# A change to a kernel

A Trainium2 kernel in raw Bass. Each change is traced through the code before it is run; then its result is given, and at the end why.

## The inputs

From the reference program:

~~~python
kernel_name = 'mk_decoder_preln_d1_seqx_r8_6f096d'
~~~

The reference program's inputs, by name, type and shape:

~~~text
x: float32 [4, 256, 256]
ctx_1024: float32 [4, 256, 128]
L0_attn_attn_norm_w: float32 [256]
L0_attn_ffn_norm_w: float32 [256]
L0_attn_qkv_w: float32 [768, 256]
L0_attn_o_w: float32 [256, 256]
L0_attn_ffn_up_w: float32 [1024, 256]
L0_attn_ffn_down_w: float32 [256, 512]
L0_xattn_Wq: float32 [128, 128]
L0_xattn_bq: float32 [128]
L0_xattn_Wk: float32 [128, 128]
L0_xattn_bk: float32 [128]
L0_ffn_w_gate: float32 [1024, 256]
L0_ffn_w_up: float32 [1024, 256]
L0_ffn_w_down: float32 [256, 1024]
~~~

## The kernel

This version passes the check below. Parts that the changes do not touch are left out, as marked.

~~~python
from contextlib import ExitStack
import numpy as np
import concourse.bass as bass
from concourse import mybir
F32 = mybir.dt.float32
BF16 = mybir.dt.bfloat16
I16 = mybir.dt.int16
ALU = mybir.AluOpType
ACT = mybir.ActivationFunctionType
AX = mybir.AxisListType
P = 128
B, S, H = 4, 256, 256
CTX = 128
TOK = B * S
TILES = TOK // P
# ... lines 16 to 21 stand in the diff
FC = FF // P
EPS = 1e-5
QMIN = 1e-5
QMAX = 127.0
ROUND = 1.5 * 2.0**23
WORD = 0x4000
ROUND_WORD = ROUND + WORD
MASKED = -1e30
TERNARY = [("qkv", HC, 3 * H), ("o", HC, H), ("down", IC, H), ("gate", HC, FF), ("up", HC, FF), ("down2", FC, H)]
STAGE_SLOTS = 2
STAGE_COLS = 2048
R = 2
VR = 3
STAGES = {
# ... lines 36 to 41 left out
    "project_qkv": ("pe", 0.65, ["z_turned"], []),
    "rope": ("dve", 1.33, ["project_qkv"], [("rope_add", R)]),
    "v_out": ("act", 0.35, ["project_qkv"], [("v_write", R)]),
    "rope_add": ("pool", 1.38, ["rope"], [("turn_qk", R)]),
    "v_write": ("sp", 0.8, ["v_out"], []),
# ... lines 47 to 60 stand in the diff
    "turn_c": ("pe", 0.1, ["quant_c"], []),
    "c_turned": ("act", 0.25, ["turn_c"], [("project_o", R)]),
    "project_o": ("pe", 0.22, ["c_turned"], []),
    "add_o": ("dve", 0.39, ["project_o", "scale_c", "centre1"], []),
    "square": ("act", 0.38, ["add_o"], []),
    "rstd2": ("pool", 1.5, ["square"], []),
    "turn_h": ("pe", 0.22, ["add_o"], []),
# ... lines 68 to 120 left out
    "store": ("sp", 0.7, ["add_out"], []),
}
FIRST_NEEDS = {"project_qkv": [("qkv_clip", 0), ("qkv_clip", 1)],
               "scale_c": [("weight_scale", 1)], "scale_a": [("weight_scale", 2)],
               "scale_f": [("weight_scale", 4)], "scale_q": [("weight_scale", 5)],
               "project_o": [("weight_out", 0)], "ffn_down": [("weight_out", 1)],
               "gate_0": [("weight_out", 3)], "ffn_down2": [("weight_out", 4)], "ffn_gate": [("fold", 0)],
               "weigh1": [("loaded", "first")], "turn_z": [("loaded", "first")], "rope": [("loaded", "rope")],
               "scores": [("loaded", "mask"), ("mask_k", 0)], "spread_v": [("clear", 0)], "rotate": [("loaded", "had")],
               "half_paired": [("weight_out", 4)]}
WARM_UP = 14
# ... lines 132 to 138 stand in the diff
               "turn_u_0": ["u_copied"], "turn_u_1": ["u_paired"],
               "hadamard_0": ["half_copied"], "hadamard_1": ["half_paired"], "ffn_down2": ["add_out"],
               "weight_sum": ["weight_scale"], "context_qk": ["context_bias", "context_bias"],
               "energy": ["energy_sum"]}
LAST_EMPTIES = {readers[k]: (name, k) for name, readers in EMPTIED_BY.items() for k in range(len(readers))
                if readers[k] not in ("context", "gated", "add_down", "weight_scale", "context_bias",
                                      "energy_sum")}
GROUPS = [(0, 1), (1, 4), (4, TILES)]
def group_of(t):
    return next(i for i, (first, after_last) in enumerate(GROUPS) if t < after_last)
TILE_LAG = 5.25
WEIGHT_RANK = [33.5, 59, -1, 32, -2.5, 161.5]
CONTEXT_RANK = -8
URGENT = {"stats1": 78, "weigh1": 24.5, "centre1": -214, "quant_z": -6, "turn_z": -71.5, "z_turned": -39,
          "project_qkv": 161, "rope": -2.5, "rope_add": 2, "v_write": 5.5, "spread_v": 199, "qk_turned": -19,
          "mask_k": 7.5, "scores": 123, "shift": 9.5, "exp": -18, "turn_p": 124.5, "p_turned": 106.5,
          "apply_p": -27, "context": -76.5, "quant_c": 26.5, "turn_c": -214, "c_turned": 2,
          "project_o": 40.5, "add_o": 6, "square": -11, "rstd2": -39.5, "turn_h": -5, "h_turned": -22,
# ... lines 157 to 167 left out
TABLE_LOAD = 1.3
TABLE_RANK = 620.0
def table_of(name):
    return "exp" if name in ("exp", "energy_exp") else "silu" if name.startswith("silu") else None
# ... lines 172 to 178 stand in the diff
    for k, (name, (engine, cost, needs, readers)) in enumerate(STAGES.items()):
        if name in EMPTIED_BY:
            last = set(EMPTIED_BY[name])
            readers = readers + [x for s in last.union(*(STAGES[l][2] for l in last)) - {name}
                                 if name in STAGES[s][2] or s in last for x in STAGES[s][3]]
        for t in range(TILES) if name != "mask_k" else (0,):
# ... lines 185 to 187 left out
    for t in range(TILES):
        i = group_of(t)
        nodes["stats1", t][2].append(("loaded", f"tokens{i}"))
        nodes["centre1", t][2].append(("rstd1", i))
        nodes["quant_z", t][2].append(("scale1", i))
        nodes["rope", t][2].append(("scale_z", i))
        nodes["v_out", t][2].append(("scale_z", i))
        nodes["mix", t][2].extend(("att_turned", 2 * (t // 2) + i) for i in range(2))
    for i, (first, after_last) in enumerate(GROUPS):
        n, rank = after_last - first, TILE_LAG * first
        nodes["norm1", i] = ("pool", 0.6 + 0.15 * n, [("stats1", t) for t in range(first, after_last)],
                             rank + URGENT.get("norm1", 0))
        nodes["rstd1", i] = ("pool", 1.1 + 0.2 * n, [("norm1", i)], rank + URGENT.get("rstd1", 0))
        nodes["scale1", i] = ("dve", 0.75, [("norm1", i)] + [("weigh1", t) for t in range(first, after_last)],
                              rank + URGENT.get("scale1", 0))
        nodes["scale_z", i] = ("pool", 0.26, [("scale1", i), ("weight_scale", 0)],
                               rank + URGENT.get("scale_z", 0))
    nodes["spread_k", 0] = ("sp", 0.01, [("qk_turned", 0)], nodes["spread_k", 0][3])
# ... lines 206 to 212 stand in the diff
    for c in range(HC):
        nodes["qkv_round", c] = ("dve", 0.45, [("weight_scale", 0)], WEIGHT_RANK[0])
        nodes["qkv_out", c] = ("act", 0.70, [("qkv_round", c)], WEIGHT_RANK[0])
        nodes["qkv_clip", c] = ("dve", 0.30, [("qkv_out", c)], WEIGHT_RANK[0])
    for i, (_, c, m) in enumerate(TERNARY):
        rank, n = WEIGHT_RANK[i], c * m / 1000
        if i < STAGE_SLOTS:
            free = [("loaded", f"weight{2 * i}")]
        else:
            j = i - STAGE_SLOTS
            free = [("weight_load", j)]
            nodes["weight_load", j] = ("sp", 0.7, [("weight_out", j - 1)] if j else [("qkv_out", 1)], rank)
        nodes["weight_abs", i] = ("act", 0.22 + (0.83 * n if i else 0.65), free, rank)
# ... lines 226 to 244 stand in the diff
    nodes = graph()
    order = {e: [] for e in ("pe", "act", "dve", "pool", "sp")}
    held = [(None, 0)] * BANKS
    taken = {}
    free_at = dict.fromkeys(order, 0.0) | FREE_AT
    end = {("loaded", what): time for what, time in LOADED.items()}
# ... lines 251 to 253 left out
    while any(waiting.values()):
        for e in order:
# ... lines 256 to 258 left out
            for node in waiting[e].items():
                _, _, after, rank = nodes[node]
# ... lines 261 to 263 left out
                if node[0] in EMPTIED_BY:
                    empty = [p for p in held if not p[0] or end.get(p[0], 1e9) <= now]
                    if len(empty) < len(EMPTIED_BY[node[0]]):
# ... lines 267 to 269 left out
                if best is None or (rank, node) < best:
                    best = (rank, node)
            if best:
# ... lines 273 to 282 left out
                for n, reader in enumerate(EMPTIED_BY.get(node[0], [])):
# ... lines 284 to 289 left out
ORDER, TAKEN, PLANNED = plan()
def build(nc, x_in, qkv_w, o_w, down_w, gate_w, upper_w, down2_w, first_in, context_in, rope_in, mask_in, up_in,
          had_in, v_scratch, x_out):
    with ExitStack() as stack:
        def sb(name, shape, dt=F32):
# ... lines 295 to 308 stand in the diff
        had, had256 = had_tables[:, 0:P], had_tables[:, P:].rearrange("p (c m) -> p c m", c=HC)
        ones = sb("ones", [P, P])
        staging = sb("staging", [P, STAGE_SLOTS, STAGE_COLS])
        ternary = [sb(f"w_{n}", [P, c * m], BF16) for n, c, m in TERNARY]
# ... lines 313 to 318 left out
        att = sb("att", [P, 2, S])
        attT = sb("attT", [P, B, HC, S])
# ... lines 321 to 324 left out
        zT = sb("zT", [P, TILES, HC, P], BF16)
        rc = sb("rc", [P, R, 2 * H])
        rs = sb("rs", [P, R, 2 * H])
        rot = sb("rot", [P, R, 2 * H])
# ... lines 329 to 335 stand in the diff
        cT = sb("cT", [P, R, HC, P], BF16)
        junk = sb("junk", [P, H], BF16)
        junk4 = sb("junk4", [P, H], BF16)
        hT = sb("hT", [P, R, HC, P])
        ga = sb("ga", [P, R, INTER])
        aT = sb("aT", [P, R, IC, P], BF16)
        xT = sb("xT", [P, R, HC, P])
        x4T = sb("x4T", [P, R, HC, P])
        fq = sb("fq", [P, R, H])
        fT = sb("fT", [P, R, HC, P], BF16)
# ... lines 346 to 354 left out
        heads = sb("heads", [P, R, 2, NH])
        banks = stack.enter_context(nc.psum_tensor("banks", [P, BANKS, 512], F32))
# ... lines 357 to 364 left out
        dve_step, act_step, pool_step = sem("dve_step"), sem("act_step"), sem("pool_step")
        names = [n for n in STAGES if STAGES[n][0] != "sp" and n not in LAST_EMPTIES]
        names += ["norm1", "rstd1", "scale1", "scale_z", "turn_att"]
        done = {n: sem("done_" + n) for n in names}
# ... lines 369 to 374 left out
        v_spread = [sem(f"v_spread{i}") for i in range(VR)]
        k_spread = [sem(f"k_spread{i}") for i in range(R)]
        stored = sem("stored")
        qkv_part = TERNARY[0][2]
# ... lines 379 to 387 stand in the diff
        def ended(stage, t):
            if stage not in LAST_EMPTIES:
                return done[stage], t + 1
            name, k = LAST_EMPTIES[stage]
# ... lines 392 to 395 left out
        def _(sp):
            def load(dst, src, s):
                sp.dma_start(dst, src).then_inc(s, 16)
            def load_weight(i, src):
                _, c, m = TERNARY[i]
                if i == STAGE_SLOTS:
                    sp.wait_ge(qkv_integer, HC)
                elif i > STAGE_SLOTS:
                    sp.wait_ge(weight_integer, i - STAGE_SLOTS)
                load(staging[:, i % STAGE_SLOTS, 0:c * m].rearrange("p (c m) -> p c m", c=c),
                     src.rearrange("(c p) m -> p c m", p=P), weight_loaded[i])
            def load_tokens(first, last):
                load(xs[:, first:last, :], x_in[first * P:last * P, :].rearrange("(t p) m -> p t m", p=P),
                     x_loaded[GROUPS.index((first, last))])
            load_tokens(*GROUPS[0])
            load(first[:, :], first_in, first_loaded)
# ... lines 412 to 419 left out
            def v_write(t):
                sp.wait_ge(*ended("v_out", t))
                if t == 0:
                    sp.wait_ge(vs_set, 1)
                sp.dma_start(v_scratch[t * P:(t + 1) * P, :],
                             vs[:, t % R].rearrange("p h g d -> p (h g d)")).then_inc(v_written[t % R], 16)
            def spread_v(t):
                sp.wait_ge(v_written[t % R], 16 * (t // R + 1))
                if t < VR:
                    sp.wait_ge(cleared[(0, 1, 3)[t]], 1)
                if t >= VR:
                    sp.wait_ge(done["apply_p"], t - VR + 1)
                w = NH // 4 * (HD + 1)
                for h4 in range(4):
                    sp.dma_start(vd[BT * h4:BT * (h4 + 1), t % VR, :, h4, :],
                                 v_scratch[t * P:(t + 1) * P, w * h4:w * (h4 + 1)].rearrange(
                                     "(j k) m -> k j m", j=JB)).then_inc(v_spread[t % VR], 16)
            def spread_k(t):
                if t == 0:
                    return
                sp.wait_ge(*ended("qk_turned", t))
                if t == 1:
# ... lines 442 to 450 stand in the diff
            sources = [qkv_w, o_w, down_w, gate_w, upper_w, down2_w]
            run = {"v_write": v_write, "spread_v": spread_v, "spread_k": spread_k, "store": store,
                   "weight_load": lambda i: load_weight(i + STAGE_SLOTS, sources[i + STAGE_SLOTS])}
            for name, t in ORDER["sp"]:
                run[name](t)
            sp.wait_ge(stored, 16 * TILES)
        @block.gpsimd
        def _(pool):
            steps = [0]
            def step(ins):
                steps[0] += 1
                ins.then_inc(pool_step, 1)
                pool.wait_ge(pool_step, steps[0])
            g = nc.gpsimd
            g.memset(ones[:, :], 1.0).then_inc(consts_set, 1)
            g.memset(vs[:, :, :, :, HD:HD + 1], 1.0).then_inc(vs_set, 1)
            g.memset(sc[:, :, 40:41], -0.5).then_inc(consts_set, 1)
            pool.wait_ge(consts_set, 2)
            def clear(i):
                out = kd[:, 1] if i == 2 else vd[:, (0, 1, None, 2)[i]]
                g.memset(out, 0.0).then_inc(cleared[i], 1)
            def norm1(i):
                first, after_last = GROUPS[i]
                pool.wait_ge(done["stats1"], after_last)
                half, both, tmp = (sc[:, first:after_last, k] for k in (40, 3, 42))
                step(g.tensor_scalar(tmp, mv[:, first:after_last, 0, 1], 1.0 + EPS, EPS * EPS, ALU.mult, ALU.add))
                g.tensor_tensor(both, tmp, half, ALU.pow).then_inc(done["norm1"], 1)
            def rstd1(i):
                first, after_last = GROUPS[i]
                half, rstd, shift, tmp = (sc[:, first:after_last, k] for k in (40, 0, 12, 43))
# ... lines 481 to 483 left out
                g.tensor_scalar(shift, shift, -1.0, 1.0, ALU.mult, ALU.mult).then_inc(done["rstd1"], 1)
            def scale_z(i):
                first, after_last = GROUPS[i]
# ... lines 487 to 489 left out
                g.tensor_scalar(sc[:, first:after_last, 6], sc[:, first:after_last, 20], wscale[:, 0:1], 1.0 / QMAX,
                                ALU.mult, ALU.mult).then_inc(done["scale_z"], 1)
            def weight_round(i):
# ... lines 493 to 498 left out
            def energy_norm(i):
                free, before = free_of("energy", i)
                pool.wait_ge(free, before + 1)
                g.tensor_scalar(att[:, i % 2, :], att[:, i % 2, :], attm[:, 2, i:i + 1], -1.0 / S,
                                ALU.mult, ALU.add).then_inc(attention_ready, 1)
            def fold(_):
                pool.wait_ge(up_loaded, 16)
                for c in range(HC):
                    last = g.tensor_scalar(upw[:, c, :], upw[:, c, :], norm2w[:, c:c + 1], 1.0, ALU.mult, ALU.mult)
                    last.then_inc(up_ready, 1)
# ... lines 509 to 520 left out
            def dequant(t, at, out, w, stage, unit=1.0):
# ... lines 522 to 524 left out
                return g.tensor_scalar(sc[:, t, out:out + 1], sc[:, t, at:at + 1], wscale[:, w:w + 1], unit,
                                       ALU.mult, ALU.mult)
            def scale_c(t):
                dequant(t, 22, 7, 1, "context").then_inc(done["scale_c"], 1)
# ... lines 529 to 535 left out
            def butterfly(t):
# ... lines 537 to 540 left out
                pairs = ha[:, t % R, :].rearrange("p (g two w) -> p two g w", two=2, w=P)
                out = hb[:, t % R, :].rearrange("p (g two w) -> p two g w", two=2, w=P)
                g.tensor_tensor(out[:, 0], pairs[:, 0], pairs[:, 1], ALU.add).then_inc(done["butterfly"], 1)
                g.tensor_tensor(out[:, 1], pairs[:, 0], pairs[:, 1], ALU.subtract).then_inc(done["butterfly"], 1)
            def rope_add(t):
                pool.wait_ge(*ended("rope", t))
                if t >= R:
                    pool.wait_ge(done["turn_qk"], t - R + 1)
                half = rot[:, t % R, :].rearrange("p (g two d) -> p two g d", two=2, d=HD // 2)
                c = rc[:, t % R, :].rearrange("p (two g d) -> p two g d", two=2, d=HD // 2)
                s = rs[:, t % R, :].rearrange("p (two g d) -> p two g d", two=2, d=HD // 2)
                g.tensor_tensor(half[:, 0], c[:, 0], s[:, 1], ALU.subtract)
                g.tensor_tensor(half[:, 1], c[:, 1], s[:, 0], ALU.add).then_inc(done["rope_add"], 1)
            def rstd2(t):
                pool.wait_ge(done["square"], t + 1)
                step(g.tensor_scalar(sc[:, t, 41:42], sc[:, t, 5:6], 1.0 / H, EPS, ALU.mult, ALU.add))
                g.tensor_tensor(sc[:, t, 4:5], sc[:, t, 41:42], sc[:, t, 40:41], ALU.pow)
                g.tensor_tensor(xs[:, t, :], xs[:, t, :], xhat[:, t, :], ALU.add).then_inc(done["rstd2"], 1)
            def rstd3(t):
                pool.wait_ge(done["add_down"], t + 1)
                step(g.tensor_scalar(sc[:, t, 41:42], mv[:, t, 1, 1:2], EPS, 1.0, ALU.add, ALU.mult))
                g.tensor_tensor(sc[:, t, 1:2], sc[:, t, 41:42], sc[:, t, 40:41], ALU.pow).then_inc(done["rstd3"], 1)
            def rstd4(t):
                pool.wait_ge(done["square4"], t + 1)
                step(g.tensor_scalar(sc[:, t, 41:42], sc[:, t, 14:15], 1.0 / H, EPS, ALU.mult, ALU.add))
                g.tensor_tensor(sc[:, t, 2:3], sc[:, t, 41:42], sc[:, t, 40:41], ALU.pow).then_inc(done["rstd4"], 1)
            run = {"weight_round": weight_round, "scale_z": scale_z, "scale_c": scale_c,
                   "scale_a": scale_a, "scale_f": scale_f, "scale_q": scale_q, "fold": fold, "energy_norm": energy_norm, "quant_z": quant_z,
# ... lines 569 to 574 left out
        def _(act):
            steps = [0]
            def step(ins):
                steps[0] += 1
                ins.then_inc(act_step, 1)
                act.wait_ge(act_step, steps[0])
# ... lines 581 to 600 left out
            def context_bias(i):
                act.wait_ge(context_product, i + 1)
                for k in range(2):
                    a.activation(qkx[:, i, k * 512:(k + 1) * 512], place("context_qk", i, k), ACT.Identity,
                                 bias=bqk[:, i:i + 1]).then_inc(free_of("context_qk", i, k)[0], 1)
            def energy_exp(i):
                act.wait_ge(energy_largest, i + 1)
                if i >= 2:
                    act.wait_ge(done["turn_att"], i - 1)
# ... lines 610 to 613 left out
            def turned(name, t, out, before, integers=False):
# ... lines 615 to 618 left out
                if integers:
                    src = place(made, t).bitcast(I16)[:, 0:out.shape[1] * P].rearrange("p (c m) -> p c m", m=P)
                    ins = a.activation(out, src, ACT.Copy, bias=-float(WORD))
                else:
                    src = place(made, t)[:, 0:out.shape[1] * P].rearrange("p (c m) -> p c m", m=P)
# ... lines 624 to 627 left out
            def v_out(t):
                act.wait_ge(done["project_qkv"], t + 1)
# ... lines 630 to 632 left out
                a.activation(vs[:, t % R, :, :, 0:HD],
                             place("project_qkv", t, 1)[:, 0:H].rearrange("p (h g d) -> p h g d", h=4, d=HD), ACT.Copy,
                             scale=sc[:, t, 6:7]).then_inc(free_of("project_qkv", t, 1)[0], 1)
            def qk_turned(t):
                if t > R:
                    act.wait_ge(k_spread[t % R], k_count(t - R))
                turned("qk", t, qkT[:, t % R], "scores")
            def exp(t):
                act.wait_ge(*ended("shift", t))
                p = pr[:, t % R]
                a.activation(p, p, ACT.Exp, scale=HD ** -0.5).then_inc(done["exp"], 1)
            def p_turned(t):
# ... lines 645 to 647 left out
            def square(t):
                act.wait_ge(*ended("add_o", t))
# ... lines 650 to 671 left out
            def quant_c(t):
                quantise(t, 22, ctx[:, t % R, :], "context").then_inc(done["quant_c"], 1)
# ... lines 674 to 699 left out
            def copied(made, t, out, before):
# ... lines 701 to 703 left out
                a.copy(out, place(made, t)).then_inc(free_of(made, t)[0], 1)
# ... lines 705 to 710 left out
            run = {"weight_abs": weight_abs, "weight_out": weight_out, "qkv_out": qkv_out,
                   "context_bias": context_bias, "energy_exp": energy_exp,
                   "att_turned": att_turned, "z_turned": z_turned, "v_out": v_out, "qk_turned": qk_turned,
                   "exp": exp, "p_turned": p_turned, "c_turned": c_turned, "square": square, "square4": square4,
# ... lines 715 to 718 left out
                   "u_copied": u_copied, "half_copied": half_copied, "q_turned_0": lambda t: q_turned(t, 0),
                   "q_turned_1": lambda t: q_turned(t, 1)}
            for name, t in ORDER["act"]:
                run[name](t)
# ... lines 723 to 728 stand in the diff
                    pe.wait_ge(free, before)
                return place(name, t, k)
            def turn_tile(name, t, src, chunks, after):
                pe.wait_ge(*ended(after, t))
                out = claim(name, t)
                for c in range(chunks):
                    last = nc.tensor.transpose(out[:, c * P:(c + 1) * P], src[:, c * P:(c + 1) * P], ident)
                last.then_inc(done[name], 1)
            def turn_integers(name, t, src, chunks, after):
                pe.wait_ge(*ended(after, t))
                out = claim(name, t).bitcast(BF16)
                words = src.bitcast(BF16).rearrange("p (m two) -> p two m", two=2)[:, 0]
                for c in range(chunks):
                    last = nc.tensor.transpose(out[:, c * P:(c + 1) * P], words[:, c * P:(c + 1) * P], identb)
                last.then_inc(done[name], 1)
            def product(out, left, right, chunks):
                for c in range(chunks):
                    last = m(out, left[:, c, :], right[:, c, :], start=(c == 0), stop=(c == chunks - 1))
                return last
            def weight_sum(i):
                pe.wait_ge(weight_added, i + 1)
                out = claim("weight_sum", i)
# ... lines 751 to 754 left out
            def context_qk(i):
                pe.wait_ge(context_loaded, 16)
                for n in range(2):
                    last = m(claim("context_qk", i, n), wqkT[:, i * CTX:(i + 1) * CTX],
                             ctxT[:, n * 512:(n + 1) * 512], start=True, stop=True)
                last.then_inc(context_product, 1)
            def energy(i):
# ... lines 762 to 766 left out
                out = claim("energy", i)
                m(out[:, 0:S], qkx[:, 0, i * P:(i + 1) * P], qkx[:, 1, b * S:(b + 1) * S],
                  start=True, stop=True).then_inc(energy_ready, 1)
            def turn_att(i):
                pe.wait_ge(attention_ready, i + 1)
                out = claim("turn_att", i)
                for c in range(HC):
                    last = nc.tensor.transpose(out[:, c * P:(c + 1) * P], att[:, i % 2, c * P:(c + 1) * P], ident)
                last.then_inc(done["turn_att"], 1)
            def turn_z(t):
                if t == 0:
                    pe.wait_ge(first_loaded, 16)
                turn_integers("turn_z", t, z[:, t, :], HC, "quant_z")
            def project_qkv(t):
                pe.wait_ge(*ended("z_turned", t))
                if t == 0:
                    pe.wait_ge(qkv_ready, HC)
                left = zT[:, t]
                product(claim("project_qkv", t, 0), left, w_qkv[:, :, 0:2 * H], HC)
                product(claim("project_qkv", t, 1)[:, 0:H], left, w_qkv[:, :, 2 * H:3 * H],
                        HC).then_inc(done["project_qkv"], 1)
            def turn_qk(t):
                turn_tile("turn_qk", t, rot[:, t % R, :], 4, "rope_add")
# ... lines 790 to 806 stand in the diff
            def apply_p(t):
                pe.wait_ge(*ended("p_turned", t))
                pe.wait_ge(v_spread[t % VR], 64 * (t // VR + 1))
# ... lines 810 to 818 stand in the diff
                turn_integers("turn_c", t, ctx[:, t % R, :], HC, "quant_c")
            def project_o(t):
                pe.wait_ge(*ended("c_turned", t))
                if t == 0:
                    pe.wait_ge(weight_integer, 1)
                product(claim("project_o", t)[:, 0:H], cT[:, t % R], w_o, HC).then_inc(done["project_o"], 1)
            def turn_h(t):
                turn_tile("turn_h", t, xhat[:, t, :], HC, "add_o")
            def ffn_up(name, t, n):
                pe.wait_ge(*ended("h_turned", t))
                if t == 0:
                    pe.wait_ge(up_ready, HC)
                product(claim(name, t), hT[:, t % R], upw[:, :, n * INTER:(n + 1) * INTER], HC).then_inc(done[name], 1)
            def turn_a(t):
                turn_integers("turn_a", t, ga[:, t % R, :], IC, "quant_a")
            def ffn_down(t):
# ... lines 835 to 837 left out
                product(claim("ffn_down", t)[:, 0:H], aT[:, t % R], w_down, IC).then_inc(done["ffn_down"], 1)
            def turn_xln(t):
                turn_tile("turn_xln", t, xs[:, t, :], HC, "add_down")
            def mix(t):
# ... lines 842 to 845 left out
                product(claim("mix", t)[:, 0:H], xT[:, t % R], attT[:, b], HC).then_inc(done["mix"], 1)
            def turn_x3(t):
                turn_tile("turn_x3", t, xs[:, t, :], HC, "add_mix")
            def rotate(t):
# ... lines 850 to 852 left out
                product(claim("rotate", t)[:, 0:H], x4T[:, t % R], had256, HC).then_inc(done["rotate"], 1)
            def turn_f(t):
                turn_integers("turn_f", t, fq[:, t % R, :], HC, "quant_f")
            def gate_up(name, t, weights, n):
# ... lines 857 to 859 left out
                product(claim(name, t), fT[:, t % R], weights[:, :, 512 * n:512 * (n + 1)],
                        HC).then_inc(done[name], 1)
            def turn_u(t, n):
                turn_tile(f"turn_u_{n}", t, gu[:, t % R, 512 * n:512 * (n + 1)], 4, f"gated2_{n}")
            def hadamard(t, n):
                pe.wait_ge(*ended("u_paired", t))
                out = claim(f"hadamard_{n}", t)
                for c, chunk in enumerate((2 * n, 2 * n + 1, 2 * n + 4, 2 * n + 5)):
                    last = m(out[:, c * P:(c + 1) * P], uT[:, t % R, chunk, :], had, start=True, stop=True)
                last.then_inc(done[f"hadamard_{n}"], 1)
            def turn_q(t, n):
                turn_integers(f"turn_q_{n}", t, hb[:, t % R, 512 * n:512 * (n + 1)], 4, f"quant_q_{n}")
            def ffn_down2(t):
# ... lines 873 to 877 left out
                for c in range(FC):
                    by_bits = 4 * (c // 2 % 2) + 2 * (c // 4) + c % 2
                    last = m(out, qT[:, t % R, c, :], w_down2[:, by_bits, :], start=(c == 0), stop=(c == FC - 1))
                last.then_inc(done["ffn_down2"], 1)
# ... lines 882 to 900 left out
        def _(dve):
            steps = [0]
            v = nc.vector
            def step(ins):
                steps[0] += 1
                ins.then_inc(dve_step, 1)
                dve.wait_ge(dve_step, steps[0])
            def empties(name, t, ins, k=0):
                ins.then_inc(free_of(name, t, k)[0], 1)
# ... lines 910 to 913 left out
            def weight_scale(i):
# ... lines 915 to 924 left out
            def qkv_round(c):
                raw = qkv_chunk(staging[:, 0], c)
                v.tensor_scalar(raw, raw, winv[:, 0:1], ROUND, ALU.mult, ALU.add).then_inc(qkv_rounded, 1)
# ... lines 928 to 933 left out
                v.tensor_reduce(attm[:, 0, i:i + 1], place("energy", i)[:, 0:S], AX.X, ALU.max,
                                negate=True).then_inc(energy_largest, 1)
            def energy_sum(i):
# ... lines 937 to 943 left out
            def factored_quant_scale(t, at, src, norm, factor):
# ... lines 945 to 947 left out
                step(v.reciprocal(s[:, at + 1:at + 2], s[:, at:at + 1]))
                return v.tensor_scalar(s[:, at + 1:at + 2], s[:, at + 1:at + 2], s[:, factor:factor + 1], QMAX,
                                       ALU.mult, ALU.mult)
            def stats(t, n):
                step(v.bn_stats(bn[:, t, n, :], xs[:, t, :]))
# ... lines 953 to 956 left out
            def weigh1(t):
# ... lines 958 to 960 left out
                step(v.scalar_tensor_tensor(z[:, t, :], xs[:, t, :], mv[:, t, 0, 0:1], norm1w, ALU.subtract, ALU.mult))
                v.tensor_reduce(sc[:, t, 20:21], z[:, t, :], AX.X, ALU.max,
                                apply_absolute_value=True).then_inc(done["weigh1"], 1)
            def scale1(i):
                first, after_last = GROUPS[i]
                dve.wait_ge(done["norm1"], i + 1)
                dve.wait_ge(done["weigh1"], after_last)
                both, largest, inverse = (sc[:, first:after_last, k] for k in (3, 20, 21))
                step(v.tensor_tensor(largest, largest, both, ALU.mult))
                step(v.tensor_scalar(largest, largest, QMIN, None, ALU.max))
                step(v.reciprocal(inverse, largest))
                v.scalar_tensor_tensor(inverse, inverse, QMAX, both, ALU.mult, ALU.mult).then_inc(done["scale1"], 1)
            def rope(t):
                qk = place("project_qkv", t, 0).rearrange("p (g d) -> p g d", d=HD // 2)
                dve.wait_ge(done["project_qkv"], t + 1)
                dve.wait_ge(done["scale_z"], group_of(t) + 1)
                if t == 0:
                    dve.wait_ge(rope_loaded, 16)
                if t >= R:
                    dve.wait_ge(done["rope_add"], t - R + 1)
                def times(out, table):
                    return v.scalar_tensor_tensor(out[:, t % R, :].rearrange("p (g d) -> p g d", d=HD // 2), qk,
                                                  sc[:, t, 6:7], table[:, t % 2, :].unsqueeze(1).broadcast_to(
                                                      [P, 4 * NH, HD // 2]), ALU.mult, ALU.mult)
                times(rc, cos)
# ... lines 986 to 1003 stand in the diff
                    dve.wait_ge(done["turn_c"], t - R + 1)
                c = ctx[:, t % R, :]
                sums = place("apply_p", t)[:, 0:NH * (HD + 1)].rearrange("p (h d) -> p h d", d=HD + 1)
                step(v.reciprocal(heads[:, t % R, 1, :].unsqueeze(2), sums[:, :, HD:HD + 1]))
                read("apply_p", t, v.tensor_tensor(
                    c.rearrange("p (h d) -> p h d", d=HD), sums[:, :, 0:HD],
                    heads[:, t % R, 1, :].unsqueeze(2).broadcast_to([P, NH, HD]), ALU.mult))
                quant_scale(t, 22, c).then_inc(done["context"], 1)
            def add_o(t):
                dve.wait_ge(done["project_o"], t + 1)
                dve.wait_ge(done["scale_c"], t + 1)
                empties("project_o", t, v.scalar_tensor_tensor(
                    xhat[:, t, :], place("project_o", t)[:, 0:H], sc[:, t, 7:8], xhat[:, t, :], ALU.mult, ALU.add))
            def gated(t):
# ... lines 1018 to 1020 left out
                read("ffn_value", t, v.scalar_tensor_tensor(a, place("ffn_value", t), sc[:, t, 4:5], a, ALU.mult,
                                                            ALU.mult))
# ... lines 1023 to 1034 left out
            def largest_f(t):
                dve.wait_ge(done["rotate"], t + 1)
                dve.wait_ge(done["rstd4"], t + 1)
                factored_quant_scale(t, 26, place("rotate", t)[:, 0:H], 2, 2).then_inc(done["largest_f"], 1)
# ... lines 1039 to 1064 left out
            def add_out(t):
                dve.wait_ge(done["ffn_down2"], t + 1)
                dve.wait_ge(done["scale_q"], t + 1)
                empties("ffn_down2", t, v.scalar_tensor_tensor(
                    xs[:, t, :], place("ffn_down2", t)[:, 0:H], sc[:, t, 9:10], xs[:, t, :], ALU.mult, ALU.add))
            run = {"weight_scale": weight_scale, "qkv_abs": qkv_abs,
                   "qkv_round": qkv_round, "qkv_clip": qkv_clip, "weigh1": weigh1, "scale1": scale1,
                   "energy_max": energy_max, "energy_sum": energy_sum, "stats1": stats1,
                   "rope": rope, "mask_k": mask_k, "shift": shift, "context": context, "add_o": add_o,
                   "gated": gated, "add_down": add_down, "add_mix": add_mix, "largest_f": largest_f,
                   "gated2_0": lambda t: gated2(t, 0), "gated2_1": lambda t: gated2(t, 1),
                   "u_paired": u_paired, "half_paired": half_paired, "largest_q": largest_q, "add_out": add_out}
            for name, t in ORDER["dve"]:
                run[name](t)
def layouts(x, ctx_1024, L0_attn_attn_norm_w, L0_attn_ffn_norm_w, L0_attn_qkv_w, L0_attn_o_w, L0_attn_ffn_up_w,
            L0_attn_ffn_down_w, L0_xattn_Wq, L0_xattn_bq, L0_xattn_Wk, L0_xattn_bk, L0_ffn_w_gate, L0_ffn_w_up,
            L0_ffn_w_down):
    qk = L0_attn_qkv_w[:2 * H].reshape(2, NH, 2, HD // 2, H).transpose(2, 0, 1, 3, 4).reshape(2 * H, H)
    val = L0_attn_qkv_w[2 * H:].reshape(NH // 4, 4, HD, H).transpose(1, 0, 2, 3).reshape(H, H)
    qkv = np.concatenate([qk, val]).T
    inv_freq = (1.0 / np.float32(10000.0) ** (np.arange(0, HD, 2, dtype=np.float32) / np.float32(HD))).astype(np.float32)
    angle = np.outer(np.arange(S, dtype=np.float32), inv_freq).astype(np.float32).astype(np.float64)
    by_tile = lambda a: a.reshape((S // P, P) + a.shape[1:]).swapaxes(0, 1).astype(np.float32)
# ... lines 1088 to 1094 stand in the diff
        had = np.block([[had, had], [had, -had]])
        sizes[had.shape[0]] = had
    centred = sizes[H] * (np.arange(H) > 0)
    eye = np.eye(P)
    bf16 = mybir.dt.np(BF16)
    rows = lambda w: np.tile(w[None, :], (P, 1))
    together = lambda *a: np.concatenate([w.reshape(P, -1) for w in a], axis=1)
    chunks = lambda w: w.reshape(w.shape[0] // P, P, -1).swapaxes(0, 1)
    f32 = lambda w: w.astype(np.float32)
    return [
# ... lines 1105 to 1111 stand in the diff
        ("up", together(L0_attn_ffn_norm_w.reshape(HC, P).T, chunks(L0_attn_ffn_up_w.T))),
        ("had", together(f32(sizes[P] / np.sqrt(FF)), chunks(f32(centred / np.sqrt(H))))),
    ]
def kernel(**inputs):
# ... lines 1116 to 1119 left out
    for name, a in layouts(**{k: np.asarray(v) for k, v in inputs.items()}):
        a = np.ascontiguousarray(a)
# ... lines 1122 to 1124 left out
    scratch = nc.dram_tensor("v_scratch", (TOK, NH * (HD + 1)), F32).ap()
    build(nc, *args, scratch, out)
    result = run_bass_kernel_spmd(nc, [arrays], core_ids=[0])
    return result.results[0]["out"].reshape(B, S, H)
~~~

## The check

Each version is built for the chip and then run in the instruction-level simulator with its race detector on. The run must end, and the outputs must be finite and agree with the reference within bounds. A version can fail by a data race, a semaphore race, a deadlock, NaN or inf, wrong values, a read of memory that it has not written, or a refusal by the build. The simulator fills memory that was never written with NaN and refuses most reads of bytes that still belong to an earlier tile. The race detector takes semaphore waits and drains, with what follows from them, as order. Queue order serves between TensorE's matmuls and transposes, except in the row-tile case below; on another engine it does not order a compute instruction's write after an earlier compute instruction's read, whatever the distance. It also counts as data races, when nothing orders them, two engines on one PSUM bank and 32-partition quadrant, reads included; two matmuls from different row tiles of one tiling mode into one bank and quadrant; and two Pool instructions in which different Q7 cores both read or both write the same 16 partitions, the cores being counted from each operand's start partition. A wait on an engine's compute instruction covers its earlier compute instructions. Most reads of SBUF or PSUM bytes last written under another tensor's name are refused, padding included.

## Change 1, to the kernel above

~~~diff
--- before.py
+++ after.py
@@ -16,6 +16,7 @@
 HC = H // P
 NH, HD, BT = 16, 16, 32
 JB = P // BT
+HALF = P // 2
 INTER = 512
 IC = INTER // P
 FF = 1024
@@ -47,14 +48,14 @@
     "spread_v": ("sp", 2.4, ["v_write"], [("apply_p", VR)]),
     "turn_qk": ("pe", 0.44, ["rope_add"], []),
     "qk_turned": ("act", 0.46, ["turn_qk"], [("scores", R), ("spread_k", R)]),
-    "mask_k": ("dve", 1.7, ["qk_turned"], []),
-    "spread_k": ("sp", 5.3, ["qk_turned"], [("scores", R)]),
-    "scores": ("pe", 1.15, ["spread_k"], []),
+    "mask_k": ("dve", 1.55, ["qk_turned"], []),
+    "spread_k": ("sp", 2.65, ["qk_turned"], [("scores", R)]),
+    "scores": ("pe", 0.7, ["spread_k"], []),
     "shift": ("dve", 1.33, ["scores"], [("turn_p", R)]),
     "exp": ("act", 0.5, ["shift"], []),
     "turn_p": ("pe", 0.44, ["exp"], []),
     "p_turned": ("act", 0.46, ["turn_p"], [("apply_p", R)]),
-    "apply_p": ("pe", 0.66, ["p_turned", "spread_v"], []),
+    "apply_p": ("pe", 0.55, ["p_turned", "spread_v"], []),
     "context": ("dve", 1.47, ["apply_p"], [("turn_c", R)]),
     "quant_c": ("act", 0.37, ["context"], []),
     "scale_c": ("pool", 0.24, ["context"], []),
@@ -132,7 +133,7 @@
 BANKS = 8
 EMPTIED_BY = {"turn_" + n: [n + "_turned"] for n in ("att", "z", "qk", "p", "c", "h", "a", "xln", "x3", "f")}
 EMPTIED_BY |= {f"turn_q_{i}": [f"q_turned_{i}"] for i in range(2)}
-EMPTIED_BY |= {"project_qkv": ["rope", "v_out"], "scores": ["shift"], "apply_p": ["context"], "project_o": ["add_o"],
+EMPTIED_BY |= {"project_qkv": ["rope", "v_out"], "scores": ["shift", "shift"], "apply_p": ["context"], "project_o": ["add_o"],
                "ffn_gate": ["silu"], "ffn_value": ["gated"], "ffn_down": ["add_down"], "mix": ["add_mix"],
                "rotate": ["quant_f"],
                "gate_0": ["silu2_0"], "gate_1": ["silu2_1"], "up_0": ["gated2_0"], "up_1": ["gated2_1"],
@@ -172,7 +173,7 @@
 LATENCY = {"sp": 2.2, "act": 0.17, "pe": 0.24, "dve": 0.13, "pool": 0.12, "weight_load": 6.3}
 CLEAR_RANK = [2, -7.5, -9.5, 0]
 FREE_AT = {"pool": 1.0, "dve": 1.5, "pe": 5.5, "act": 3.0}
-LOADED = {"tokens0": 3.0, "weight0": 4.2, "weight1": 5.2, "first": 5.0, "tokens1": 6.5, "rope": 7.5, "context": 8.8,
+LOADED = {"tokens0": 3.0, "weight0": 4.2, "weight1": 5.2, "first": 5.4, "tokens1": 6.5, "rope": 7.5, "context": 8.8,
           "tokens2": 10.3, "weight2": 11.2, "mask": 11.5, "up": 14.3, "had": 15.2}
 def graph():
     nodes = {}
@@ -206,7 +207,7 @@
     nodes["spread_k", 1][2].append(("clear", 2))
     nodes["spread_v", 1][2].append(("clear", 1))
     nodes["spread_v", 2][2].append(("clear", 3))
-    for i, spent in enumerate((0.95, 0.95, 1.77, 0.95)):
+    for i, spent in enumerate((0.95, 0.95, 0.95, 0.95)):
         nodes["clear", i] = ("pool", spent, [], CLEAR_RANK[i])
     nodes["fold", 0] = ("pool", 2.25, [("loaded", "up")], FOLD_RANK)
     nodes["qkv_abs", 0] = ("dve", 0.85, [("loaded", "weight1")], WEIGHT_RANK[0])
@@ -226,19 +227,19 @@
         nodes["weight_sum", i] = ("pe", 0.3, [("weight_abs", i)] + ([] if i else [("qkv_abs", 0)]), rank)
         nodes["weight_scale", i] = ("dve", 0.33, [("weight_sum", i)], rank)
         if i:
-            nodes["weight_round", i - 1] = ("pool", 0.2 + 1.82 * n, [("weight_scale", i)], rank)
+            nodes["weight_round", i - 1] = ("pool", 0.4 + 1.82 * n, [("weight_scale", i)], rank)
             nodes["weight_out", i - 1] = ("act", 0.06 + 0.84 * n, [("weight_round", i - 1)], rank)
     for i in range(2):
-        nodes["context_qk", i] = ("pe", 1.75, [("loaded", "context")], CONTEXT_RANK)
+        nodes["context_qk", i] = ("pe", 2.5, [("loaded", "context")], CONTEXT_RANK)
         nodes["context_bias", i] = ("act", 1.1, [("context_qk", i)], CONTEXT_RANK)
     for i in range(2 * B):
         rank = CONTEXT_RANK + 2 + 2 * i
-        nodes["energy", i] = ("pe", 0.43, [("context_bias", 1)] + ([("turn_att", i - 2)] if i >= 2 else []), rank)
+        nodes["energy", i] = ("pe", 0.5, [("context_bias", 1)] + ([("turn_att", i - 2)] if i >= 2 else []), rank)
         nodes["energy_max", i] = ("dve", 0.34, [("energy", i)], rank)
         nodes["energy_exp", i] = ("act", 0.45, [("energy_max", i)] + ([("turn_att", i - 2)] if i >= 2 else []), rank)
-        nodes["energy_sum", i] = ("dve", 0.08, [("energy_exp", i)], rank)
+        nodes["energy_sum", i] = ("dve", 0.12, [("energy_exp", i)], rank)
         nodes["energy_norm", i] = ("pool", 0.44, [("energy_sum", i)], rank)
-        nodes["turn_att", i] = ("pe", 0.22, [("energy_norm", i)], rank)
+        nodes["turn_att", i] = ("pe", 0.3, [("energy_norm", i)], rank)
         nodes["att_turned", i] = ("act", 0.30, [("turn_att", i)], rank)
     return nodes
 def plan():
@@ -295,14 +296,14 @@
             return stack.enter_context(nc.sbuf_tensor(name, shape, dt))
         def sem(name):
             return stack.enter_context(nc.semaphore(name))
-        first = sb("first", [P, H + P + P // 2 + 8])
+        first = sb("first", [P, H + P + P // 2 + NH // 4])
         norm1w, ident, own_head = first[:, 0:H], first[:, H:H + P], first[:, H + P + P // 2:]
         identb = first[:, H + P:H + P + P // 2].bitcast(BF16)
         context_tables = sb("context_tables", [P, 2 + 2 * CTX + TOK])
         bqk, wqkT, ctxT = context_tables[:, 0:2], context_tables[:, 2:2 + 2 * CTX], context_tables[:, 2 + 2 * CTX:]
         rope_tables = sb("rope_tables", [P, 2 * S // P * (HD // 2)])
         cos, sin = (rope_tables[:, :].rearrange("p (n t d) -> p n t d", n=2, d=HD // 2)[:, n] for n in range(2))
-        mask = sb("mask", [P, NH * BT], BF16)
+        mask = sb("mask", [P, NH // 2 * BT], BF16)
         up_tables = sb("up_tables", [P, HC + HC * 2 * INTER])
         norm2w, upw = up_tables[:, 0:HC], up_tables[:, HC:].rearrange("p (c m) -> p c m", c=HC)
         had_tables = sb("had_tables", [P, P + HC * H])
@@ -329,7 +330,7 @@
         vs = sb("vs", [P, R, 4, NH // 4, HD + 1])
         vd = sb("vd", [P, VR, JB, 4, NH // 4 * (HD + 1)])
         qkT = sb("qkT", [P, R, 4, P])
-        kd = sb("kd", [P, R, HC, 8, P])
+        kd = sb("kd", [P, R, HC, NH // 4, P])
         pr = sb("pr", [P, R, NH, BT])
         pT = sb("pT", [P, R, 4, P])
         ctx = sb("ctx", [P, R, H])
@@ -379,9 +380,12 @@
         def qkv_chunk(buffer, c):
             return buffer[:, c * qkv_part:(c + 1) * qkv_part]
         def k_count(t):
-            return 128 * (t // R + (1 if t % R else 0))
+            return 16 * NH // 4 * (t // R + (1 if t % R else 0))
         def place(name, t, k=0):
             return banks[:, TAKEN[name, t, k][0], :]
+        def both_scores(t):
+            low, high = sorted(TAKEN["scores", t, k][0] for k in range(2))
+            return banks[:, low:high + 1:high - low, 0:2 * P]
         def free_of(name, t, k=0):
             i, before = TAKEN[name, t, k]
             return bank_free[i], before
@@ -442,9 +446,11 @@
                     sp.wait_ge(cleared[2], 1)
                 if t >= R:
                     sp.wait_ge(done["scores"], t - R + 1)
-                for h in range(8):
-                    sp.dma_start(kd[HD * h:HD * (h + 1), t % R, :, h, :],
-                                 qkT[HD * h:HD * (h + 1), t % R, 2:4, :]).then_inc(k_spread[t % R], 16)
+                for h in range(NH // 4):
+                    out = kd[:, t % R, :, h, :].rearrange("(r q) c m -> r q c m", r=2)
+                    src = qkT[:, t % R, 2:4, :].rearrange("(r q) c m -> r q c m", r=2)
+                    sp.dma_start(out[:, HD * h:HD * (h + 1)],
+                                 src[:, HD * h:HD * (h + 1)]).then_inc(k_spread[t % R], 16)
             def store(t):
                 sp.wait_ge(*ended("add_out", t))
                 sp.dma_start(x_out[t * P:(t + 1) * P, :], xs[:, t, :]).then_inc(stored, 16)
@@ -723,6 +729,8 @@
         @block.tensor
         def _(pe):
             m = nc.tensor.matmul
+            def half_scores(t, r):
+                return both_scores(t)[:, r, :]
             def claim(name, t, k=0):
                 free, before = free_of(name, t, k)
                 if before:
@@ -790,17 +798,23 @@
             def scores(t):
                 pe.wait_ge(*ended("qk_turned", t))
                 if t == 0:
-                    pe.wait_ge(done["mask_k"], 8)
+                    pe.wait_ge(done["mask_k"], NH // 4)
                     pe.wait_ge(mask_loaded, 16)
                 else:
                     pe.wait_ge(k_spread[t % R], k_count(t))
-                out = claim("scores", t)
-                m(out, identb, mask[:, :], start=True, stop=False, skip_group_check=True)
+                claim("scores", t, 0)
+                claim("scores", t, 1)
+                parts = [(r, j) for j in range(JB) for r in range(2)]
+                for r, j in parts:
+                    m(half_scores(t, r)[BT * j:BT * (j + 1), :], identb[HALF * r:HALF * (r + 1), HALF * r:HALF * r + BT],
+                      mask[HALF * r:HALF * (r + 1), :], start=True, stop=False, skip_group_check=True,
+                      tile_position=(HALF * r, BT * j))
                 for c in range(HC):
-                    for j in range(JB):
-                        last = m(out[BT * j:BT * (j + 1), c * 256:(c + 1) * 256], qkT[:, t % R, c, BT * j:BT * (j + 1)],
-                                 kd[:, t % R, c, :, BT * j:BT * (j + 1)], start=False, stop=(c == HC - 1),
-                                 skip_group_check=True, tile_position=(0, BT * j))
+                    for r, j in parts:
+                        last = m(half_scores(t, r)[BT * j:BT * (j + 1), c * P:(c + 1) * P],
+                                 qkT[HALF * r:HALF * (r + 1), t % R, c, BT * j:BT * (j + 1)],
+                                 kd[HALF * r:HALF * (r + 1), t % R, c, :, BT * j:BT * (j + 1)], start=False,
+                                 stop=(c == HC - 1), skip_group_check=True, tile_position=(HALF * r, BT * j))
                 last.then_inc(done["scores"], 1)
             def turn_p(t):
                 turn_tile("turn_p", t, pr[:, t % R].rearrange("p h k -> p (h k)"), 4, "exp")
@@ -810,9 +824,10 @@
                 out = claim("apply_p", t)
                 W = HD + 1
                 for g in range(4):
+                    by_half = 2 * (g % 2) + g // 2
                     for j in range(JB):
                         last = m(out[BT * j:BT * (j + 1), 4 * W * g:4 * W * (g + 1)],
-                                 pT[:, t % R, g, BT * j:BT * (j + 1)], vd[:, t % VR, j, :, W * g:W * (g + 1)],
+                                 pT[:, t % R, by_half, BT * j:BT * (j + 1)], vd[:, t % VR, j, :, W * g:W * (g + 1)],
                                  start=True, stop=True, tile_position=(0, BT * j))
                 last.then_inc(done["apply_p"], 1)
             def turn_c(t):
@@ -986,18 +1001,20 @@
                 empties("project_qkv", t, times(rs, sin))
             def mask_k(_):
                 dve.wait_ge(*ended("qk_turned", 0))
-                for h in range(8):
+                for h in range(NH // 4):
                     v.tensor_scalar(kd[:, 0, :, h, :], qkT[:, 0, 2:4, :], own_head[:, h:h + 1], None,
                                     ALU.mult).then_inc(done["mask_k"], 1)
             def shift(t):
                 dve.wait_ge(done["scores"], t + 1)
                 if t >= R:
                     dve.wait_ge(done["turn_p"], t - R + 1)
-                s = place("scores", t).rearrange("p (h k) -> p h k", k=BT)
-                step(v.tensor_reduce(heads[:, t % R, 0, :], s, AX.X, ALU.max))
-                empties("scores", t, v.tensor_tensor(pr[:, t % R], s,
-                                                       heads[:, t % R, 0, :].unsqueeze(2).broadcast_to([P, NH, BT]),
-                                                       ALU.subtract))
+                s = both_scores(t).rearrange("p r (h k) -> p r h k", k=BT)
+                largest = heads[:, t % R, 0, :].rearrange("p (r h) -> p r h", r=2)
+                step(v.tensor_reduce(largest, s, AX.X, ALU.max))
+                last = v.tensor_tensor(pr[:, t % R].rearrange("p (r h) k -> p r h k", r=2), s,
+                                       largest.unsqueeze(3).broadcast_to([P, 2, NH // 2, BT]), ALU.subtract)
+                empties("scores", t, last, 0)
+                empties("scores", t, last, 1)
             def context(t):
                 dve.wait_ge(done["apply_p"], t + 1)
                 if t >= R:
@@ -1088,7 +1105,7 @@
     cos = by_tile(np.cos(angle))
     sin = by_tile(np.sin(angle))
     later = np.arange(BT)[None, :] > (np.arange(P) % BT)[:, None]
-    mask = np.tile(np.where(later, MASKED, 0.0), (1, NH))
+    mask = np.tile(np.where(later, MASKED, 0.0), (1, NH // 2))
     had = np.ones((1, 1))
     sizes = {}
     while had.shape[0] < 256:
@@ -1105,7 +1122,7 @@
         ("x", x.reshape(TOK, H)), ("qkv_w", qkv), ("o_w", L0_attn_o_w.T), ("down_w", L0_attn_ffn_down_w.T),
         ("gate_w", L0_ffn_w_gate.T), ("upper_w", L0_ffn_w_up.T), ("down2_w", L0_ffn_w_down.T),
         ("first", together(rows(L0_attn_attn_norm_w), f32(eye), eye.astype(bf16).view(np.float32),
-                           f32(np.repeat(np.eye(8), HD, axis=0)))),
+                           f32(np.tile(np.repeat(np.eye(NH // 4), HD, axis=0), (2, 1))))),
         ("context", together(L0_xattn_bq, L0_xattn_bk, L0_xattn_Wq.T, L0_xattn_Wk.T,
                              ctx_1024.reshape(TOK, CTX).T)),
         ("rope", together(cos, sin)), ("mask", mask.astype(bf16)),
~~~

### Trace

1. Hunks in order.
- `HALF = 64` is new.
- Costs of `mask_k`, `spread_k`, `scores`, `apply_p` change.
- `EMPTIED_BY["scores"]` now has two entries, so two PSUM banks per tile.
- `LOADED`, `clear`, `weight_round`, context and energy costs change.
- `first` shrinks to 4 `own_head` columns, `mask` to 256, `kd` to `[P, R, HC, 4, P]`.
- `k_count` now steps by 64, and `both_scores` is added.
- `spread_k` issues four DMAs with a partition split; `half_scores` is added.
- `scores` uses 64-row tiles, and `apply_p` permutes `pT` chunks.
- `mask_k` runs four times, `shift` reads two banks, and the host mask and head selector change.

2. Costs. They feed `plan()`, which emits `ORDER` and `TAKEN`. The kernel's waits carry correctness, so different costs give another order from the same dependency graph. Could a bank claim deadlock? The planner tests `len(empty) < len(EMPTIED_BY[node[0]])`, now 2 for `scores`, against 8 banks. The assignment lines are left out, but `project_qkv` already takes two banks through the same path.

3. Bank release. `claim("scores", t, 0)` and `claim("scores", t, 1)` wait for each bank's earlier emptying. `shift` calls `empties` for k=0 and k=1 on the same `last`, so one completion increments two semaphores. `LAST_EMPTIES` becomes `shift -> ("scores", 1)`. `exp` waits on `ended("shift", t)`, and bank k=1 is incremented by that final subtract, so `pr` is complete. Is the swap by `sorted` harmful? No: both banks are claimed before the writes and released together, whichever k is lower. The body of `read` is unseen, so the printed lines do not settle the limit on increments per instruction.

4. `both_scores`. For banks 2 and 5 the slice is `2:6:3`, giving 2 and 5; for 3 and 4 it is `3:5:1`, giving 3 and 4. Width is 256 fp32, 1 KiB of each 2 KiB bank. Each matmul output from `[:, r, :]` stays in one bank. The intermediate banks are not addressed.

5. Mask matmuls. For r=1, j=3, lhsT is `identb[64:128, 64:96]`, K=64, M=32; rhs is `mask[64:128, :]`, 256 wide. Output row m takes mask row 64+m, whose rule is `p % 32`, so the same rows serve every j. Output is partitions 96:128, tile position (64, 96), matching both operands' starts. Both are bf16. The host array is `NH // 2 * BT` = 256 wide, equal to the buffer.

6. Accumulation flags. Each start=True clears one quadrant of one bank. The eight (r, j) pairs name eight distinct bank-quadrants. The Trainium skill's PSUM page says `first_mm` clears bank × written quadrants, and later unflagged matmuls add where bits are set. The mask set all 256 columns; c=0 then adds to 0:128 and c=1 to 128:256. Do different row tiles meet in one bank? r=0 always uses the low bank and r=1 the high, so no. Reuse by another matmul follows a reader's release.

7. Heads. `rot` is (q/k, head, 16), so chunk c, partition 64r+16h+d holds head 8c+4r+h. `own_head` is a 4-wide repeat tiled twice, hence `[128, 4]`; `first` is 256+128+64+4 columns on both sides. `kd[64r:64r+64, t, c, :, 32j:32j+32]` is 4×32 = 128 columns, matching the output. The block diagonal is right separately in each half.

8. `shift`. `s` is `[P, 2, 8, 32]` with the order (r, c, h). `largest` is `[P, 2, 8]`, broadcast over 32. `pr` receives slot 8r+4c+h. Only one distinct tensor input is PSUM; `largest` and `pr` are SBUF. The `step` orders reduction before subtraction. The existing wait on `turn_p` protects `pr` from the earlier reader.

9. `apply_p`. `pT` chunk 2r+c contains heads 8c+4r+h, which is original group g=2c+r. For g=0,1,2,3, `by_half` is 0,2,1,3, exactly 2r+c. Rows 32h+k match `vd`'s h4 blocks, and output columns remain ordered by g. The consumer's head order survives.

10. Semaphores for K. Four DMAs give 64. For t=1, `k_count(1)` is 64×(0+1)=64; t=2 is 64×(1+0)=64 in slot 0; t=3 is 128; t=7 is 64×4=256. Slot 0's t=0 is made by `mask_k`: four increments meet `NH // 4` = 4. Is a partial count usable? The wait takes the full sum of four, and the next set for a slot waits on `done["scores"]`, whose PE issuer already observed the previous full count. Source reuse waits for `k_count(t - R)` too.

11. Initialisation. `mask_k` writes all 128 partitions, both c and four h of slot 0. `clear(2)` zeros `kd[:, 1]`, and t=1 waits on it. Later DMAs overwrite only the diagonal, preserving zeros.

12. The new DMA pattern. `"(r q) c m -> r q c m"`, then `[:, 16h:16h+16]`, gives `[2, 16, 2, 128]`: for h=3, partitions 48:64 and 112:128. Logically source and destination agree. Their first dimension steps 64 partitions and their second steps one. The Trainium skill's DMA page warns that a non-leading partition step is mis-addressed on the chip: it would run along a row into neighbouring tensors. It also says such a pattern builds and runs. Under flat tensor indexing the bytes are exactly those required; under the chip's reading this would be a foreign or unwritten read. The printed material does not show which reading the simulator applies, nor how the builder treats the four dimensions. This suspicion stays open.

13. Forecast. Bank ownership, tile positions, head permutation, zeroing and counts are consistent. The riskiest access is the split-partition `sp.dma_start` in `spread_k`: its logical shapes and the `k_count` wait close it under flat indexing, while chip-accurate addressing would turn it into a foreign read. A pass is expected by a narrow margin, with that read as the main alternative.

Verdict before the run: it passes the check (chance of passing: 57 in 100).

### Result

The version was refused by the build.

~~~text
AssertionError: Cannot rearrange SBTensorHandle or PSumTensorHandle across different partitions
  line 1143, in kernel: build(nc, *args, scratch, out)
  line 399, in build: @block.sync
  line 461, in _: run[name](t)
  line 450, in spread_k: out = kd[:, t % R, :, h, :].rearrange("(r q) c m -> r q c m", r=2)
~~~

## Trying a fix

Step 12 names the split-partition access in `spread_k` and leaves open how the builder treats it. The message settles that: it refuses `kd[:, t % R, :, h, :].rearrange("(r q) c m -> r q c m", r=2)` as a rearrangement across partitions; `src` repeats the slip. A repair can take one contiguous partition run per DMA, with a matching `k_count`.

~~~diff
--- before.py
+++ after.py
@@ -381,5 +381,5 @@
             return buffer[:, c * qkv_part:(c + 1) * qkv_part]
         def k_count(t):
-            return 16 * NH // 4 * (t // R + (1 if t % R else 0))
+            return 16 * NH // 2 * (t // R + (1 if t % R else 0))
         def place(name, t, k=0):
             return banks[:, TAKEN[name, t, k][0], :]
@@ -447,9 +447,7 @@
                 if t >= R:
                     sp.wait_ge(done["scores"], t - R + 1)
-                for h in range(NH // 4):
-                    out = kd[:, t % R, :, h, :].rearrange("(r q) c m -> r q c m", r=2)
-                    src = qkT[:, t % R, 2:4, :].rearrange("(r q) c m -> r q c m", r=2)
-                    sp.dma_start(out[:, HD * h:HD * (h + 1)],
-                                 src[:, HD * h:HD * (h + 1)]).then_inc(k_spread[t % R], 16)
+                for h in range(NH // 2):
+                    sp.dma_start(kd[HD * h:HD * (h + 1), t % R, :, h % (NH // 4), :],
+                                 qkT[HD * h:HD * (h + 1), t % R, 2:4, :]).then_inc(k_spread[t % R], 16)
             def store(t):
                 sp.wait_ge(*ended("add_out", t))
~~~

Eight plain DMAs cover partitions 0 to 127 in runs of 16; `h % (NH // 4)` picks the same head column in both halves. Their 128 increments match the new `k_count`, which both `scores` and `qk_turned` use. The planner cost of 2.65 stays an estimate and moves no wait. Remaining risks were hidden by the early refusal: the stepped bank slice in `both_scores`, two `empties` on one instruction, and the 64-row tile positions. Chance of passing: 77 in 100.

The patched version was refused by the build.

~~~text
AssertionError: I-2978: 2 semaphore updates (bank_free5, bank_free6) on one instruction; bass accepts 1. The compiler would reject bank_free6. Put bank_free6 on a later instruction.
  line 913, in build: @block.vector
  line 1093, in _: run[name](t)
  line 1015, in shift: empties("scores", t, last, 1)
  line 922, in empties: ins.then_inc(free_of(name, t, k)[0], 1)
~~~

### A second try, on top of the first

The first try's cause held: `spread_k` now builds, and a second fault that it hid shows. The message counts two semaphore updates, bank_free5 and bank_free6, on one instruction, where one is accepted. In `shift`, change 1 puts the whole subtraction in `last` and calls `empties("scores", t, last, 0)` and then `empties("scores", t, last, 1)`; each adds a `then_inc` for the bank of its k. The second call is refused. `EMPTIED_BY` gives `scores` two entries, so each bank still needs its own increment. A repair has to put them on two instructions, with k=1 last, because `ended("shift", t)` waits on that one. Subtracting one bank per instruction supplies this; `both_scores` sorts banks, so each k must also select its sorted half of `pr` and `largest`.

~~~diff
--- before.py
+++ after.py
@@ -1010,8 +1010,10 @@
                 largest = heads[:, t % R, 0, :].rearrange("p (r h) -> p r h", r=2)
                 step(v.tensor_reduce(largest, s, AX.X, ALU.max))
-                last = v.tensor_tensor(pr[:, t % R].rearrange("p (r h) k -> p r h k", r=2), s,
-                                       largest.unsqueeze(3).broadcast_to([P, 2, NH // 2, BT]), ALU.subtract)
-                empties("scores", t, last, 0)
-                empties("scores", t, last, 1)
+                for k in range(2):
+                    r = int(TAKEN["scores", t, k][0] > TAKEN["scores", t, 1 - k][0])
+                    part = slice(NH // 2 * r, NH // 2 * (r + 1))
+                    empties("scores", t, v.tensor_tensor(
+                        pr[:, t % R, part, :], place("scores", t, k)[:, 0:2 * P].rearrange("p (h k) -> p h k", k=BT),
+                        heads[:, t % R, 0, part].unsqueeze(2).broadcast_to([P, NH // 2, BT]), ALU.subtract), k)
             def context(t):
                 dve.wait_ge(done["apply_p"], t + 1)
~~~

Each subtraction now carries one increment and reads only the bank that it releases, while the stepped reduction has already finished with both. The k=1 subtraction comes last, so the wait in `exp` covers both halves of `pr`. The two parts of 8 heads fill all 16. The calls for the matmuls and the two-bank reduction have already been accepted; what remains is the rest of the build, how the race detector follows the stepped bank slice and the row tiles, and the values. Chance of passing: 83 in 100.

The patched version passed the check.

The pass confirms the two patches together: contiguous DMA runs with the matching `k_count`, and one bank release per subtraction. It was not run on a chip. The patch cures both faults, adding no wait. That `exp` waits on the bank of k=1 rests in part on left-out lines: `ended` prints `name, k = LAST_EMPTIES[stage]`, but not what it then returns. It gives up the halved DMA count in `spread_k`, now eight again, and the single subtraction over both banks. The `spread_k` cost of 2.65 came in with four DMAs and should be set again.

## Why change 1 failed

Two rules of the builder decide the case. The first is that a `rearrange` on a raw SBUF or PSUM tensor (the message's `SBTensorHandle` or `PSumTensorHandle`) may not split the partition dimension. Before the change, `spread_k` took one run, `HD * h:HD * (h + 1)`, in dim 0 for each DMA, so the rule never came up. The assertion comes before this loop makes any DMA.

The second is that one instruction takes at most one `then_inc`. Before the change `scores` held one bank, and `shift` released it with one increment on its subtraction. With two banks there are two releases, which need two instructions. `context_bias` already releases its two banks so, one `activation` for each k.

The DVE block is built after the SP block, so the first refusal hid the second.

On a chip. The build refuses this version, so no program exists and nothing reaches a chip.

The trace in hindsight. Step 12 picked out the right statement, then left open how the builder treats it, and step 13 let the logical shapes carry the forecast. It relied on the Trainium skill's DMA page, which says such an SBUF view builds and runs; the message disagrees for this `rearrange`. The printed code gave a hint: `rearrange` calls on SBUF and PSUM views keep `p` whole as their first axis, while `(c p)` and `(t p)` splits stand on DRAM arguments such as `src` and `x_in`. Both new views in `spread_k` break that pattern.

Step 3 found the second fault's place, two increments on the same `last`, and left the limit open. Its statement that "one completion increments two semaphores" is false: the build refuses the second increment. Step 13 then dropped the doubt and called the DMA read "the main alternative". After the first try the build stopped exactly there. The head arithmetic of steps 7 to 9 recounts correctly. So do the counts of step 10 for four DMAs; the patched version has eight and counts 128 for each tile.

To carry over. When a change adds a `rearrange` on an SBUF or PSUM view, check that the partition axis stays whole. When a change adds a semaphore update, for a bank release or anything else, check that each instruction carries at most one `then_inc`, and carry every doubt left open in a step into the forecast.
